# Deeper buffering of the scan's decay and state tiles, with a retuned interleave of delta, tail and prologue work

A Trainium2 kernel in raw Bass, reviewed for correctness before it was run.

## The reference

~~~python
import numpy as np
import jax
import jax.numpy as jnp
def _softmax(x, axis=-1):
    return jax.nn.softmax(x, axis=axis)
def _gelu(x):
    return jax.nn.gelu(x, approximate=True)
def _silu(x):
    return jax.nn.silu(x)
def _sigmoid(x):
    return jax.nn.sigmoid(x)
def _layernorm(x, axis=-1, eps=1e-05):
    m = jnp.mean(x, axis=axis, keepdims=True)
    v = jnp.var(x, axis=axis, keepdims=True)
    return (x - m) / jnp.sqrt(v + eps)
def _scatter_add(tgt, idx, src, axis=0):
    return tgt.at[idx].add(src)
def _segment_sum(src, seg, n):
    return jax.ops.segment_sum(src, seg, n)
kernel_name = 'mk_adaln_d1_jaxref_r4_9f0040'
def setup_inputs(seed: int=0):
    np.random.seed(seed)
    _w = jnp.asarray
    def _L0_attn_setup():
        import jax, jax.numpy as jnp
        import numpy as np
        D_INNER = 256
        STATE = 16
        DT_RANK = 64
        def _combine(carry, nxt):
            a1, b1 = carry
            a2, b2 = nxt
            return (a1 * a2, a2 * b1 + b2)
        key = jax.random.key(seed)
        k_u, k_x, k_dt, k_b = jax.random.split(key, 4)
        u = jax.random.normal(k_u, (2, 512, D_INNER), dtype=jnp.float32)
        A_log = jnp.broadcast_to(jnp.log(jnp.arange(1, STATE + 1, dtype=jnp.float32))[None, :], (D_INNER, STATE))
        W_x = jax.random.normal(k_x, (DT_RANK + 2 * STATE, D_INNER), dtype=jnp.float32) * 0.02
        W_dt = jax.random.normal(k_dt, (D_INNER, DT_RANK), dtype=jnp.float32) * 0.02
        dt_init = jnp.exp(jax.random.uniform(k_b, (D_INNER,), dtype=jnp.float32) * (np.log(0.1) - np.log(0.001)) + np.log(0.001))
        b_dt = dt_init + jnp.log(-jnp.expm1(-dt_init))
        D_param = jnp.ones((D_INNER,), dtype=jnp.float32)
        return {'u': u, 'A_log': A_log, 'W_x': W_x, 'W_dt': W_dt, 'b_dt': b_dt, 'D_param': D_param}
    _L0_attn_in = _L0_attn_setup()
    def _L0_ffn_setup():
        import jax, jax.numpy as jnp
        import numpy as np
        TOP_K = 2
        key = jax.random.key(seed)
        k1, k2, k3 = jax.random.split(key, 3)
        B, S, H, E = (4, 512, 256, 8)
        hidden_states = jax.random.normal(k1, (B, S, H), dtype=jnp.float32)
        Wg = jax.random.normal(k2, (H, E), dtype=jnp.float32) * H ** (-0.5)
        We = jax.random.normal(k3, (E, H, H), dtype=jnp.float32) * H ** (-0.5)
        be = jnp.zeros((E, H), dtype=jnp.float32)
        return {'hidden_states': hidden_states, 'Wg': Wg, 'We': We, 'be': be}
    _L0_ffn_in = _L0_ffn_setup()
    _L0_c = _w((lambda *s: np.random.randn(*s).astype(np.float32) * 0.05)(8, 256))
    _L0_wmod = _w((lambda *s: np.random.randn(*s).astype(np.float32) * 0.05)(256, 6 * 256) * 256 ** (-0.5))
    _d = {'L0_attn_u': _L0_attn_in['u'], 'L0_attn_A_log': _L0_attn_in['A_log'], 'L0_attn_W_x': _L0_attn_in['W_x'], 'L0_attn_W_dt': _L0_attn_in['W_dt'], 'L0_attn_b_dt': _L0_attn_in['b_dt'], 'L0_attn_D_param': _L0_attn_in['D_param'], 'L0_ffn_Wg': _L0_ffn_in['Wg'], 'L0_ffn_We': _L0_ffn_in['We'], 'L0_ffn_be': _L0_ffn_in['be'], 'L0_c': _L0_c, 'L0_wmod': _L0_wmod}
    _x0 = _d['L0_attn_u']
    _d['L0_attn_u'] = jax.random.normal(jax.random.fold_in(jax.random.key(seed), 1), (8, 1024, 256), dtype=_x0.dtype)
    del _x0
    return _d
def reference(L0_attn_u, L0_attn_A_log, L0_attn_W_x, L0_attn_W_dt, L0_attn_b_dt, L0_attn_D_param, L0_ffn_Wg, L0_ffn_We, L0_ffn_be, L0_c, L0_wmod):
    def _L0_attn_ref(u, A_log, W_x, W_dt, b_dt, D_param):
        import jax, jax.numpy as jnp
        import numpy as np
        D_INNER = 256
        STATE = 16
        DT_RANK = 64
        def _combine(carry, nxt):
            a1, b1 = carry
            a2, b2 = nxt
            return (a1 * a2, a2 * b1 + b2)
        N = A_log.shape[1]
        dt_rank = W_dt.shape[1]
        x_dbl = jnp.einsum('bld,ed->ble', u, W_x)
        dt_raw = x_dbl[..., :dt_rank]
        B_sel = x_dbl[..., dt_rank:dt_rank + N]
        C_sel = x_dbl[..., dt_rank + N:]
        dt = jax.nn.softplus(jnp.einsum('blr,dr->bld', dt_raw, W_dt) + b_dt)
        A = -jnp.exp(A_log)
        A_bar = jnp.exp(dt[..., None] * A)
        dB_u = (dt * u)[..., None] * B_sel[:, :, None, :]
        _, h = jax.lax.associative_scan(_combine, (A_bar, dB_u), axis=1)
        y = jnp.einsum('bldn,bln->bld', h, C_sel)
        return y + u * D_param
    def _L0_ffn_ref(hidden_states, Wg, We, be):
        import jax, jax.numpy as jnp
        import numpy as np
        TOP_K = 2
        B, S, H = hidden_states.shape
        T = B * S
        x = hidden_states.reshape(T, H)
        probs = jax.nn.softmax(x @ Wg, axis=-1)
        top_vals, top_idx = jax.lax.top_k(probs, TOP_K)
        gates = top_vals / jnp.sum(top_vals, axis=-1, keepdims=True)
        expert_out = jnp.einsum('th,ehd->etd', x, We) + be[:, None, :]
        tok = jnp.arange(T)[:, None]
        sel = expert_out[top_idx, tok, :]
        out = jnp.sum(gates[..., None] * sel, axis=1)
        return out.reshape(B, S, H)
    x = L0_attn_u
    mod = (_silu(L0_c) @ L0_wmod).reshape(L0_c.shape[0], 6, 1, -1)
    sa, ca, ga, sb, cb, gb = (mod[:, 0], mod[:, 1], mod[:, 2], mod[:, 3], mod[:, 4], mod[:, 5])
    ga = (2 * (ga >= 0) - 1) * jnp.maximum(jnp.abs(ga), 0.25)
    gb = (2 * (gb >= 0) - 1) * jnp.maximum(jnp.abs(gb), 0.25)
    h = _layernorm(x, axis=-1) * (1 + ca) + sa
    x = x + ga * _L0_attn_ref(h, L0_attn_A_log, L0_attn_W_x, L0_attn_W_dt, L0_attn_b_dt, L0_attn_D_param)
    h = _layernorm(x, axis=-1) * (1 + cb) + sb
    x = x + gb * _L0_ffn_ref(h, L0_ffn_Wg, L0_ffn_We, L0_ffn_be)
    return x
_drawn_inputs = setup_inputs
def setup_inputs(seed=0):
    import zlib
    import numpy as np
    out = dict(_drawn_inputs(seed))
    spreads = {'L0_attn_D_param': (1.0, 0.2), 'L0_ffn_be': (0.0, 0.448)}
    factors = {'L0_attn_A_log': 8.0, 'L0_attn_W_x': 5.976, 'L0_attn_W_dt': 8.0, 'L0_attn_b_dt': 7.774}
    for name, (base, spread) in spreads.items():
        noise = np.random.default_rng([zlib.crc32(name.encode()), seed]).standard_normal(out[name].shape)
        drawn = base * np.exp(spread * noise) if base else spread * noise
        out[name] = jnp.asarray(drawn.astype(out[name].dtype))
    for name, factor in factors.items():
        out[name] = (out[name] * factor).astype(out[name].dtype)
    return out
~~~

## The kernel before

This version passed the check below.

~~~python
from contextlib import ExitStack
import concourse.bass as bass
from concourse import mybir
ALU = mybir.AluOpType
ACT = mybir.ActivationFunctionType
AX = mybir.AxisListType
F32 = mybir.dt.float32
F32R = mybir.dt.float32r
NB, L, D, N, R, E = 8, 1024, 256, 16, 64, 8
P, BLK, CH = 128, 8, 512
EPS = 1e-5
SEM_MAX = 1500
class Queue:
    def __init__(self, ctx, nc, name):
        self.ctx, self.nc, self.name = ctx, nc, name
        self.items, self.n, self.k, self.sem = [], SEM_MAX, 0, None
    def do(self, fn, *after):
        if self.n >= SEM_MAX:
            self.sem = self.ctx.enter_context(self.nc.semaphore(f"{self.name}{self.k}"))
            self.k, self.n = self.k + 1, 0
        self.n += 1
        self.items.append((fn, after, self.sem, 1))
        return (self.sem, self.n)
    def dma(self, dst, src, sem, count, *after):
        self.items.append((lambda e: e.dma_start(dst, src), after, sem, 16))
        return (sem, 16 * count)
    def issue(self, eng):
        seen = {}
        for fn, after, sem, by in self.items:
            for s, v in after:
                if seen.get(id(s), 0) < v:
                    eng.wait_ge(s, v)
                    seen[id(s)] = v
            if fn is not None:
                fn(eng).then_inc(sem, by)
def adaln_block(nc, x, A_log, WxT, WdtT, b_dt, D_par, Wg, We, be, cT, wmod, out):
    with ExitStack() as ctx:
        def sb(name, shape, dt=F32):
            return ctx.enter_context(nc.sbuf_tensor(name, shape, dt))
        def sem(name):
            return ctx.enter_context(nc.semaphore(name))
        pe, act, dve, pool, sp = (Queue(ctx, nc, q) for q in ("pe", "act", "dve", "pool", "sp"))
        ps = ctx.enter_context(nc.psum_tensor("ps", [P, 8, CH], F32))
        BR, Y, MB = (0, 1, 2), (3, 4), (5, 6, 7)
        X = sb("X", [P, 3, BLK, D])
        xh = sb("xh", [P, BLK, D])
        hT = sb("hT", [P, 2, 2, L])
        h2T = sb("h2T", [P, 2, L])
        dt = sb("dt", [P, 2, L])
        dtu = sb("dtu", [P, 2, L])
        rows = sb("rows", [R + E, L])
        dtr, gT = rows[0:R], rows[R:R + E]
        S = sb("S", [P, 2, L], F32R)
        Cr = sb("Cr", [P, N, L])
        av = sb("av", [P, 3, CH])
        h = sb("h", [P, 4, L])
        sp_t = sb("sp_t", [P, 3, CH])
        identf = sb("identf", [P, P])
        selE = sb("selE", [P, 2 * N])
        sel = sb("sel", [P, 2 * N], F32R)
        wx = sb("wx", [P, 2, P])
        wrow = sb("wrow", [R + E, D])
        wdt, beb = wrow[0:R], wrow[R:R + E]
        we = sb("we", [P, 2, E, D])
        wg = sb("wg", [P, 2, E])
        wm = Cr[:, 0:3].rearrange("p n l -> p (n l)").rearrange("p (k m) -> p k m", k=2)
        cc = sb("cc", [P, 4, 2, NB])
        An = sb("An", [P, 3, 2, N])
        bd = sb("bd", [P, 2])
        Dp = sb("Dp", [P, 2])
        md = sb("md", [P, 6, 2, NB])
        mt = sb("mt", [P, 2, 2, NB])
        Dga = sb("Dga", [P, 2, NB])
        gbw = sb("gbw", [NB, 3, D])
        gbr = sb("gbr", [P, D])
        dga = sb("dga", [P, 2, 2, P])
        st = sb("st", [P, 2, BLK, 6])
        mv = sb("mv", [P, 2, BLK, 2])
        rs = sb("rs", [P, 2, 3, BLK])
        mhalf = sb("mhalf", [P, BLK])
        ga_t = sb("ga_t", [P, 7, BLK, E])
        gs = sb("gs", [P, 10, BLK])
        iw = sb("iw", [P, BLK, E])
        acc = sb("acc", [P, 2, D])
        s_x = [sem(f"s_x{i}") for i in range(3)]
        s_o = [sem(f"s_o{i}") for i in range(3)]
        s_w = sem("s_w")
        nw = 0
        def loadw(dst, src):
            nonlocal nw
            nw += 1
            return sp.dma(dst, src, s_w, nw)
        def load_x(b, *after):
            return sp.dma(X[:, b % 3], x[b].rearrange("(k p) d -> p k d", p=P), s_x[b % 3], b // 3 + 1, *after)
        ev_x = {0: load_x(0)}
        loadw(cc[:, 0], cT.rearrange("(k p) b -> p k b", p=P))
        loadw(wm, wmod.rearrange("(k p) m -> p k m", p=P))
        loadw(An[:, 0], A_log.rearrange("(k p) n -> p k n", p=P))
        loadw(bd[:], b_dt)
        loadw(Dp[:], D_par)
        wxv = WxT.rearrange("(k p) e -> p k e", p=P)
        loadw(wx[:, :, 0:96], wxv)
        loadw(wx[:, :, 96:128], wxv[:, :, 64:96])
        loadw(wdt, WdtT)
        loadw(wg[:], Wg.rearrange("(k p) e -> p k e", p=P))
        loadw(beb, be)
        loadw(we[:, 0], We[:, 0:P].rearrange("e p d -> p e d"))
        ev_w = loadw(we[:, 1], We[:, P:2 * P].rearrange("e p d -> p e d"))
        ev_x[1] = load_x(1)
        e = pool.do(lambda g: g.memset(identf[:], 0.0))
        ev_id = pool.do(lambda g: g.affine_select(out=identf[:], in_=identf[:], compare_op=ALU.not_equal, fill=1.0,
                                                  base=0, pattern=[[-1, P]], channel_multiplier=1), e)
        e = pool.do(lambda g: g.memset(selE[:], 0.0))
        for off in (64, 96):
            e = pool.do(lambda g, off=off: g.affine_select(out=selE[:], in_=selE[:], compare_op=ALU.not_equal,
                                                           fill=1.0, base=-off, pattern=[[-1, 2 * N]],
                                                           channel_multiplier=1), e)
        ev_sel = act.do(lambda g: g.activation(sel[:], selE[:], ACT.Copy), e)
        pool.do(lambda g: g.memset(mhalf[:], -0.5))
        for k in range(E):
            ev_c = pool.do(lambda g, k=k: g.memset(iw[:, :, k:k + 1], float(E - k)))
        e = act.do(lambda g: g.activation(An[:, 1], An[:, 0], ACT.Exp), ev_w)
        ev_A = dve.do(lambda g: g.tensor_scalar(An[:, 2], An[:, 1], -1.0, None, ALU.mult), e)
        e = act.do(lambda g: g.activation(cc[:, 1], cc[:, 0], ACT.Exp, scale=-1.0), ev_w)
        e = dve.do(lambda g: g.tensor_scalar(cc[:, 2], cc[:, 1], 1.0, None, ALU.add), e)
        e = dve.do(lambda g: g.reciprocal(cc[:, 3], cc[:, 2]), e)
        e = dve.do(lambda g: g.tensor_tensor(cc[:, 1], cc[:, 0], cc[:, 3], ALU.mult), e)
        for m in range(12):
            for k in range(2):
                ev = pe.do(lambda g, m=m, k=k: g.matmul(ps[:, MB[0], m * NB:(m + 1) * NB], wm[:, k, m * P:(m + 1) * P],
                                                        cc[:, 1, k, :], start=(k == 0), stop=(k == 1)), ev_w, e)
        ev_cs = e
        mdf = md[:].rearrange("p j h b -> p (j h b)")
        e = dve.do(lambda g: g.tensor_copy(mdf, ps[:, MB[0], 0:96]), ev)
        m_free = [e, e, e]
        for j in (1, 4):
            e = dve.do(lambda g, j=j: g.tensor_scalar(md[:, j], md[:, j], 1.0, None, ALU.add), e)
        e = dve.do(lambda g: g.scalar_tensor_tensor(out=mt[:, 0], in0=md[:, 2], scalar=-1.0, in1=md[:, 2],
                                                    op0=ALU.mult, op1=ALU.max), e)
        e = dve.do(lambda g: g.tensor_scalar(mt[:, 1], mt[:, 0], 0.25, None, ALU.max), e)
        e = dve.do(lambda g: g.tensor_scalar(mt[:, 0], md[:, 2], 0.0, 2.0, ALU.is_ge, ALU.mult), e)
        e = dve.do(lambda g: g.scalar_tensor_tensor(out=md[:, 2], in0=mt[:, 0], scalar=-1.0, in1=mt[:, 1],
                                                    op0=ALU.add, op1=ALU.mult), e)
        ev_md = dve.do(lambda g: g.tensor_tensor(Dga[:], md[:, 2], Dp[:].unsqueeze(2).to_broadcast([P, 2, NB]),
                                                 ALU.mult), e)
        for k in range(2):
            ev_wm = e = pe.do(lambda g, k=k: g.matmul(ps[0:NB, MB[1], 0:D], cc[:, 1, k, :], wm[:, k, 5 * D:6 * D],
                                                      start=(k == 0), stop=(k == 1)), ev_cs)
        m_free[1] = e = dve.do(lambda g: g.tensor_copy(gbw[:, 2], ps[0:NB, MB[1], 0:D]), e)
        e = dve.do(lambda g: g.scalar_tensor_tensor(out=gbw[:, 0], in0=gbw[:, 2], scalar=-1.0, in1=gbw[:, 2],
                                                    op0=ALU.mult, op1=ALU.max), e)
        e = dve.do(lambda g: g.tensor_scalar(gbw[:, 1], gbw[:, 0], 0.25, None, ALU.max), e)
        e = dve.do(lambda g: g.tensor_scalar(gbw[:, 0], gbw[:, 2], 0.0, 2.0, ALU.is_ge, ALU.mult), e)
        ev_gb = dve.do(lambda g: g.scalar_tensor_tensor(out=gbw[:, 2], in0=gbw[:, 0], scalar=-1.0, in1=gbw[:, 1],
                                                        op0=ALU.add, op1=ALU.mult), e)
        m_next = 0
        def take_m():
            nonlocal m_next
            while m_free[m_next] is None:
                m_next = (m_next + 1) % 3
            s = m_next
            m_next = (m_next + 1) % 3
            fr = m_free[s]
            m_free[s] = None
            return s, MB[s], fr
        def get_m():
            while sum(f is not None for f in m_free) < 2:
                yield 1
            return take_m()
        held, now, UB = set(), 0, 2 * N * 2
        tails, stage = set(), {"tail": "head"}
        def hold(what):
            while what in held:
                yield 1
            held.add(what)
        ev_hT, ev_S, ev_dt, ev_dtu, ev_dga = {}, {}, {}, {}, {}
        free_S, free_dt, free_xh = {}, {}, None
        def norm(src_ready, which, b, src, dst, dst_free):
            nonlocal free_xh
            w = which
            for k in range(BLK):
                dve.do(lambda g, k=k: g.bn_stats(st[:, w, k], src[:, k]), src_ready[k])
                yield
            for k in range(BLK):
                e = dve.do(lambda g, k=k: g.bn_aggr(mv[:, w, k], st[:, w, k]), (dve.sem, dve.n))
            e = dve.do(lambda g: g.tensor_scalar(rs[:, w, 0], mv[:, w, :, 1], EPS, None, ALU.add), e)
            e = pool.do(lambda g: g.tensor_tensor(rs[:, w, 1], rs[:, w, 0], mhalf[:], ALU.pow), e, ev_c)
            yield 4
            e = dve.do(lambda g: g.scalar_tensor_tensor(out=rs[:, w, 2], in0=mv[:, w, :, 0], scalar=-1.0,
                                                        in1=rs[:, w, 1], op0=ALU.mult, op1=ALU.mult), e)
            yield from hold("xh")
            first = free_xh
            ex = []
            for k in range(BLK):
                ex.append(act.do(lambda g, k=k: g.activation(xh[:, k], src[:, k], ACT.Identity,
                                                             bias=rs[:, w, 2, k:k + 1], scale=rs[:, w, 1, k:k + 1]),
                                 e, *([first] if first else [])))
                yield
            evs = {}
            while which == 0 and b >= 2 and b - 2 not in free_hT:
                yield 1
            if which == 0 and b >= 2:
                dst_free = [free_hT[b - 2]]
            for c in range(2):
                for hf in range(2):
                    s, bank, fr = yield from get_m()
                    for q in range(4):
                        k = 4 * c + q
                        e = pe.do(lambda g, k=k, q=q, hf=hf, bank=bank: g.transpose(
                            ps[:, bank, q * P:(q + 1) * P], xh[:, k, hf * P:(hf + 1) * P], identf[:]), ex[k], fr, ev_id)
                    free_xh = e
                    yield 1
                    evs[hf, c] = m_free[s] = act.do(
                        lambda g, hf=hf, c=c, bank=bank: g.activation(
                            dst[:, hf, c * CH:(c + 1) * CH], ps[:, bank], ACT.Identity,
                            bias=md[:, 3 * w, hf, b:b + 1], scale=md[:, 3 * w + 1, hf, b:b + 1]),
                        e, ev_md, *dst_free)
                    yield
            held.discard("xh")
            yield 1
            return evs
        free_hT, free_dga, free_spt = {}, {}, None
        free_dtr, ev_dtr = {}, {}
        def prologue(b):
            w = b % 2
            if b >= 2:
                while b >= 3 and b - 3 not in tails:
                    yield 1
                ev_x[b] = load_x(b, *([out_done[b - 3]] if b >= 3 else []))
                yield 5
            xs = X[:, b % 3]
            evs = yield from norm([ev_x[b]] * BLK, 0, b, xs, hT[:, w], [])
            ev_hT[b] = evs
            ev_dga[b] = {}
            for hf in range(2):
                ev_dga[b][hf] = dve.do(lambda g, hf=hf: g.tensor_scalar(dga[:, w, hf], identf[:], md[:, 2, hf, b:b + 1],
                                                                        None, ALU.mult), ev_id, ev_md,
                                       *([free_dga[b - 2]] if b >= 2 else []))
            ev_S[b], ev_dtr[b] = {}, {}
            for c in range(2):
                cs = slice(c * CH, (c + 1) * CH)
                s, bank, fr = yield from get_m()
                for k in range(2):
                    e = pe.do(lambda g, k=k, cs=cs, bank=bank: g.matmul(ps[:, bank], wx[:, k], hT[:, w, k, cs],
                                                                        start=(k == 0), stop=(k == 1)),
                              evs[k, c], fr, ev_w)
                    yield
                er = ev_dtr[b][c] = act.do(lambda g, cs=cs, bank=bank: g.activation(dtr[:, cs], ps[0:R, bank], ACT.Copy),
                                           e, *([free_dtr[c]] if c in free_dtr else []))
                e = act.do(lambda g, cs=cs, bank=bank: g.activation(S[R:P, w, cs], ps[R:P, bank], ACT.Copy), e,
                           *([free_S[b - 2]] if b >= 2 else []))
                ev_S[b][c] = m_free[s] = dve.do(
                    lambda g, cs=cs, bank=bank: g.tensor_tensor(S[96:P, w, cs], ps[96:P, bank],
                                                                S[96:P, w, cs].bitcast(F32), ALU.subtract), e, er)
                yield
            ev_dt[b], ev_dtu[b] = {}, {}
            while now < (b - 1) * UB + UB // 2:
                yield 1
            yield from delta(b, 0)
        def delta(b, hf):
            nonlocal free_spt
            w = b % 2
            yield from hold("spt")
            for c in range(2):
                cs = slice(c * CH, (c + 1) * CH)
                s, bank, fr = yield from get_m()
                e = free_dtr[c] = pe.do(lambda g, bank=bank, cs=cs: g.matmul(
                    ps[:, bank], wdt[:, hf * P:(hf + 1) * P], dtr[:, cs], start=True, stop=True), ev_dtr[b][c], fr)
                yield 1
                w0 = [free_spt] if free_spt else []
                e = act.do(lambda g, bank=bank: g.activation(sp_t[:, 0], ps[:, bank], ACT.Abs, bias=bd[:, hf:hf + 1]),
                           e, *w0)
                er2 = act.do(lambda g, bank=bank, cs=cs: g.activation(dt[:, hf, cs], ps[:, bank], ACT.Relu,
                                                                      bias=bd[:, hf:hf + 1]),
                             *([free_dt[hf]] if hf in free_dt else []))
                m_free[s] = er2
                yield
                e = act.do(lambda g: g.activation(sp_t[:, 1], sp_t[:, 0], ACT.Exp, scale=-1.0), e)
                e2 = act.do(lambda g: g.activation(sp_t[:, 2], sp_t[:, 1], ACT.Ln, bias=1.0), e)
                e = act.do(lambda g: g.activation(sp_t[:, 0], sp_t[:, 1], ACT.Identity, bias=1.0), e2)
                yield 3
                e = dve.do(lambda g: g.scalar_tensor_tensor(out=sp_t[:, 2], in0=sp_t[:, 0], scalar=-1.0,
                                                            in1=sp_t[:, 2], op0=ALU.add, op1=ALU.subtract), e)
                e = dve.do(lambda g: g.scalar_tensor_tensor(out=sp_t[:, 1], in0=sp_t[:, 2], scalar=-1.0,
                                                            in1=sp_t[:, 1], op0=ALU.mult, op1=ALU.add), e)
                e = dve.do(lambda g, cs=cs: g.tensor_tensor(dt[:, hf, cs], sp_t[:, 1], dt[:, hf, cs], ALU.add), e, er2)
                free_spt = ev_dt[b][hf, c] = e
                ev_dtu[b][hf, c] = dve.do(lambda g, cs=cs: g.tensor_tensor(
                    dtu[:, hf, cs], dt[:, hf, cs], hT[:, w, hf, cs], ALU.mult), e, ev_hT[b][hf, c])
                yield
            held.discard("spt")
        ev_z = {}
        out_done = {}
        acc_free = {}
        free_h2T, free_gT = None, None
        def tail(b):
            nonlocal free_h2T, free_gT
            yield from hold("tail")
            stage["tail"] = "head"
            xs = X[:, b % 3]
            ex2 = []
            for k in range(0, BLK, 2):
                s, bank, fr = yield from get_m()
                for q in range(2):
                    for hf in range(2):
                        e = pe.do(lambda g, k=k, q=q, hf=hf, bank=bank: g.transpose(
                            ps[:, bank, q * D + hf * P:q * D + (hf + 1) * P],
                            hT[:, b % 2, hf, (k + q) * P:(k + q + 1) * P], identf[:]), fr, ev_z[b][hf, k // 4])
                if k == BLK - 2:
                    free_hT[b] = e
                yield 1
                e = m_free[s] = dve.do(lambda g, k=k, bank=bank: g.tensor_tensor(
                    xs[:, k:k + 2].rearrange("p k d -> p (k d)"), ps[:, bank],
                    xs[:, k:k + 2].rearrange("p k d -> p (k d)"), ALU.add), e)
                ex2 += [e, e]
                yield
            evs = yield from norm(ex2, 1, b, xs, h2T, [free_h2T] if free_h2T else [])
            s, bank, fr = yield from get_m()
            for k in range(BLK):
                for hf in range(2):
                    e = pe.do(lambda g, k=k, hf=hf, bank=bank: g.matmul(
                        ps[:, bank, k * E:(k + 1) * E], h2T[:, hf, k * P:(k + 1) * P], wg[:, hf],
                        start=(hf == 0), stop=(hf == 1)), evs[hf, k // 4], fr)
                yield
            yield 1
            lg = ps[:, bank, 0:BLK * E].rearrange("p (k e) -> p k e", e=E)
            T = [ga_t[:, i] for i in range(7)]
            V = [gs[:, i] for i in range(10)]
            def bc(i):
                return V[i].unsqueeze(2).to_broadcast([P, BLK, E])
            def top1(e, src, j, w1, w2, oh):
                e = dve.do(lambda g: g.tensor_reduce(V[j], T[src], AX.X, ALU.max), e)
                e = dve.do(lambda g: g.tensor_tensor(T[w1], T[src], bc(j), ALU.is_equal), e)
                e = dve.do(lambda g: g.tensor_tensor(T[w2], T[w1], iw[:], ALU.mult), e, ev_c)
                e = dve.do(lambda g: g.tensor_reduce(V[j + 1], T[w2], AX.X, ALU.max), e)
                return dve.do(lambda g: g.tensor_tensor(T[oh], T[w2], bc(j + 1), ALU.is_equal), e)
            e = dve.do(lambda g: g.tensor_reduce(V[0], lg, AX.X, ALU.max), e)
            e = dve.do(lambda g: g.tensor_tensor(T[0], lg, bc(0), ALU.subtract), e)
            m_free[s] = e
            e = act.do(lambda g: g.activation(T[1], T[0], ACT.Exp), e)
            yield 2
            e = dve.do(lambda g: g.tensor_reduce(V[1], T[1], AX.X, ALU.add), e)
            e = dve.do(lambda g: g.reciprocal(V[2], V[1]), e)
            e = dve.do(lambda g: g.tensor_tensor(T[0], T[1], bc(2), ALU.mult), e)
            e = top1(e, 0, 3, 1, 2, 3)
            yield
            e = dve.do(lambda g: g.scalar_tensor_tensor(out=T[4], in0=T[3], scalar=-2.0, in1=T[0], op0=ALU.mult,
                                                        op1=ALU.add), e)
            e = top1(e, 4, 5, 1, 2, 5)
            yield
            e = dve.do(lambda g: g.tensor_tensor(T[1], T[3], T[5], ALU.add), e)
            e = dve.do(lambda g: g.tensor_tensor(V[7], V[3], V[5], ALU.add), e)
            e = dve.do(lambda g: g.reciprocal(V[8], V[7]), e)
            e = dve.do(lambda g: g.tensor_tensor(T[2], T[1], T[0], ALU.mult), e)
            eg = dve.do(lambda g: g.tensor_tensor(T[6], T[2], bc(8), ALU.mult), e, *([acc_free["g"]] if "g" in acc_free else []))
            G = T[6]
            egT = []
            for c in range(2):
                yield 2
                s, bank, fr = yield from get_m()
                for q in range(4):
                    k = 4 * c + q
                    e = pe.do(lambda g, k=k, q=q, bank=bank: g.transpose(ps[0:E, bank, q * P:(q + 1) * P], G[:, k],
                                                                         identf[:]), eg, fr)
                yield 1
                e = m_free[s] = act.do(lambda g, c=c, bank=bank: g.activation(
                    gT[:, c * CH:(c + 1) * CH], ps[0:E, bank], ACT.Copy), e, *([free_gT] if free_gT else []))
                egT.append(e)
            s, bank, fr = yield from get_m()
            e = pe.do(lambda g, bank=bank: g.matmul(ps[:, bank, 0:D], identf[0:NB, b:b + 1].to_broadcast([NB, P]),
                                                    gbw[:, 2], start=True, stop=True), ev_gb, fr)
            egb = m_free[s] = act.do(lambda g, bank=bank: g.activation(gbr[:], ps[:, bank, 0:D], ACT.Copy), e,
                                     *([acc_free["g"]] if "g" in acc_free else []))
            prev = egb
            def gate(k, q, s, bank, ready):
                nonlocal prev
                a = acc[:, k % 2]
                if q == 4:
                    e = m_free[s] = dve.do(lambda g: g.tensor_tensor(a, ps[:, bank, 0:D], a, ALU.add), ready, prev)
                    e = dve.do(lambda g: g.tensor_tensor(a, a, gbr[:], ALU.mult), e, egb)
                    e = dve.do(lambda g: g.tensor_tensor(xs[:, k], xs[:, k], a, ALU.add), e)
                    acc_free["g"] = e
                    if k % 4 == 3:
                        k0 = k - 3
                        out_done[b] = sp.dma(out[b, k0 * P:(k0 + 4) * P].rearrange("(k p) d -> p k d", p=P),
                                             xs[:, k0:k0 + 4], s_o[b % 3], 2 * (b // 3) + k // 4 + 1, e)
                    return
                for r in range(2):
                    ex = 2 * q + r
                    if ex == 0:
                        prev = dve.do(lambda g: g.tensor_scalar(a, ps[:, bank, 0:D], G[:, k, 0:1], None, ALU.mult),
                                      ready, eg)
                    else:
                        prev = dve.do(lambda g, r=r, ex=ex: g.scalar_tensor_tensor(
                            out=a, in0=ps[:, bank, r * D:(r + 1) * D], scalar=G[:, k, ex:ex + 1], in1=a,
                            op0=ALU.mult, op1=ALU.add), ready, prev)
                m_free[s] = prev
            stage["tail"] = "ffn"
            pending = None
            for k in range(BLK):
                for q in range(5):
                    s, bank, fr = yield from get_m()
                    if q < 4:
                        for hf in range(2):
                            e = pe.do(lambda g, k=k, q=q, hf=hf, bank=bank: g.matmul(
                                ps[:, bank], h2T[:, hf, k * P:(k + 1) * P],
                                we[:, hf, 2 * q:2 * q + 2].rearrange("p e d -> p (e d)"), start=(hf == 0),
                                stop=(hf == 1)), fr)
                            if hf == 0:
                                if pending:
                                    gate(*pending)
                                pending = None
                                yield
                        free_h2T = e
                    else:
                        e = pe.do(lambda g, k=k, bank=bank: g.matmul(ps[:, bank, 0:D], gT[:, k * P:(k + 1) * P], beb,
                                                                     start=True, stop=True), egT[k // 4], fr)
                        free_gT = e
                        gate(*pending)
                    pending = (k, q, s, bank, e)
                    yield
            yield
            gate(*pending)
            tails.add(b)
            held.discard("tail")
        br_free, a_free, h_free, cr_free, y_free = {}, {}, {}, {}, {}
        ev_br, ev_cr, ev_a, ev_bm, ev_h = {}, {}, {}, {}, {}
        def unit(i):
            b, r = divmod(i, UB)
            return b, r // (2 * N), r // 2 % N, r % 2
        def feed(i):
            b, hf, n, c = unit(i)
            cs, bk = slice(c * CH, (c + 1) * CH), BR[i % 3]
            ev_br[i] = pe.do(lambda g: g.matmul(ps[:, bk], sel[R:P, n:n + 1].to_broadcast([R, P]), S[R:P, b % 2, cs],
                                                start=True, stop=True),
                             ev_S[b][c], ev_sel, *([br_free[bk]] if bk in br_free else []))
            free_S[b] = ev_br[i]
            if hf == 0:
                s, bank, fr = take_m()
                e = pe.do(lambda g: g.matmul(ps[:, bank], sel[R:P, N + n:N + n + 1].to_broadcast([R, P]),
                                             S[R:P, b % 2, cs], start=True, stop=True), fr)
            ev_a[i] = act.do(lambda g: g.activation(av[:, i % 3], dt[:, hf, cs], ACT.Exp,
                                                    scale=An[:, 2, hf, n:n + 1]),
                             ev_dt[b][hf, c], ev_A, *([a_free[i % 3]] if i % 3 in a_free else []))
            free_dt[hf] = ev_a[i]
            if hf == 0:
                ev_cr[n, c] = m_free[s] = act.do(lambda g: g.activation(Cr[:, n, cs], ps[:, bank], ACT.Copy), e,
                                                 ev_wm, *([cr_free[n]] if n in cr_free else []))
        def times_b(i):
            b, hf, n, c = unit(i)
            cs, bk = slice(c * CH, (c + 1) * CH), BR[i % 3]
            ev_bm[i] = dve.do(lambda g: g.tensor_tensor(ps[:, bk], ps[:, bk], dtu[:, hf, cs], ALU.mult), ev_br[i],
                              ev_dtu[b][hf, c])
        def scan(i):
            b, hf, n, c = unit(i)
            cs, bk, slot = slice(c * CH, (c + 1) * CH), BR[i % 3], i // 2 % 4
            init = 0.0 if c == 0 else h[:, slot, CH - 1:CH]
            e = ev_h[i] = dve.do(lambda g: g.tensor_tensor_scan(h[:, slot, cs], av[:, i % 3], ps[:, bk], init,
                                                                ALU.mult, ALU.add), ev_bm[i], ev_a[i],
                                 *([h_free[slot]] if slot in h_free else []), *([ev_h[i - 1]] if c else []))
            br_free[bk] = a_free[i % 3] = e
        ev_sum = {}
        def times_c(i):
            b, hf, n, c = unit(i)
            slot, even = i // 2 % 4, (i // 2 - 1) % 4
            e = pool.do(lambda g: g.tensor_tensor(h[:, slot], h[:, slot], Cr[:, n], ALU.mult), ev_h[i],
                        ev_cr[n, 0], ev_cr[n, 1])
            if hf == 1:
                cr_free[n] = e
            if n % 2:
                ev_sum[i] = h_free[slot] = pool.do(lambda g: g.tensor_tensor(h[:, even], h[:, even], h[:, slot],
                                                                             ALU.add), e)
        def sums(i):
            b, hf, n, c = unit(i)
            w, even = b % 2, (i // 2 - 1) % 4
            for c in range(2):
                e = pe.do(lambda g, c=c: g.matmul(ps[:, Y[c]], dga[:, w, hf], h[:, even, c * CH:(c + 1) * CH],
                                                  start=(n == 1), stop=(n == N - 1)), ev_sum[i], ev_dga[b][hf],
                          *([y_free[c]] if c in y_free else []))
            h_free[even] = free_dga[b] = e
            if n == N - 1:
                return lambda: gated(b, hf, e)
        def gated(b, hf, e):
            for c in range(2):
                z = hT[:, b % 2, hf, c * CH:(c + 1) * CH]
                ev_z.setdefault(b, {})[hf, c] = y_free[c] = dve.do(lambda g, c=c, z=z: g.scalar_tensor_tensor(
                    out=z, in0=z, scalar=Dga[:, hf, b:b + 1], in1=ps[:, Y[c]], op0=ALU.mult, op1=ALU.add), e)
        work = []
        def background(i, quota, credit):
            while True:
                ready = [x for x in work if x[1] <= i and (
                    credit >= 1 if x[2] == "tail" and stage["tail"] == "ffn" else quota >= 1)]
                if not ready:
                    return credit
                x = ready[0]
                if x[2] == "tail" and stage["tail"] == "ffn" and x is first_tail():
                    credit -= 1
                else:
                    quota -= 1
                try:
                    x[1] = i + (next(x[0]) or 0)
                except StopIteration:
                    work.remove(x)
        def first_tail():
            return [x for x in work if x[2] == "tail"][0]
        def finish(pick=None):
            while work and (pick is None or pick in [x[2] for x in work]):
                for x in work:
                    x[1] = 0
                background(0, 8, 2)
            for x in work:
                x[1] = 0
        for _ in prologue(0):
            pass
        for _ in delta(0, 1):
            pass
        total = NB * UB
        late = {}
        feed(0)
        feed(1)
        times_b(0)
        QUOTA, RATE, credit = 3, 1.5, 0.0
        for i in range(total):
            b, hf, n, c = unit(i)
            now = i
            if i % UB == 0:
                if b >= 1:
                    work.append([delta(b, 1), i, "delta"])
                if b + 1 < NB:
                    work.append([prologue(b + 1), i + 4, "prologue"])
            if i % UB == 2 and b >= 1:
                work.append([tail(b - 1), i + 3, "tail"])
            if i % UB == UB // 2 - 3:
                finish("delta")
            if i % UB == UB - 3 and b + 1 < NB:
                finish("prologue")
            if i + 2 < total:
                feed(i + 2)
            if i + 1 < total:
                times_b(i + 1)
            scan(i)
            if c == 1:
                times_c(i)
                if n % 2:
                    late.setdefault(i + 4, []).append(lambda i=i: sums(i))
            for fn in late.pop(i, []):
                f = fn()
                if f:
                    late.setdefault(i + 1, []).append(f)
            credit = background(i, QUOTA, min(credit + RATE, 4))
        for k in sorted(late):
            for fn in late[k]:
                f = fn()
                if f:
                    f()
        finish()
        for _ in tail(NB - 1):
            pass
        for b in range(NB - 3, NB):
            sp.items.append((None, (out_done[b],), None, 0))
        block = ctx.enter_context(nc.Block())
        @block.sync
        def _(eng):
            sp.issue(eng)
        @block.gpsimd
        def _(eng):
            pool.issue(eng)
        @block.scalar
        def _(eng):
            eng.preload_act_table_set("natural_log_exp_and_others")
            act.issue(eng)
        @block.vector
        def _(eng):
            dve.issue(eng)
        @block.tensor
        def _(eng):
            pe.issue(eng)
def kernel(**inputs):
    import numpy as _np
    import concourse.bacc as _bacc
    from concourse import mybir as _mybir
    from concourse.bass_utils import run_bass_kernel_spmd as _run
    a = {k: _np.asarray(v) for k, v in inputs.items()}
    ins = {
        "x": a["L0_attn_u"],
        "A_log": a["L0_attn_A_log"],
        "WxT": a["L0_attn_W_x"].T,
        "WdtT": a["L0_attn_W_dt"].T,
        "b_dt": a["L0_attn_b_dt"].reshape(2, 128).T,
        "D_par": a["L0_attn_D_param"].reshape(2, 128).T,
        "Wg": a["L0_ffn_Wg"],
        "We": a["L0_ffn_We"],
        "be": a["L0_ffn_be"],
        "cT": a["L0_c"].T,
        "wmod": a["L0_wmod"],
    }
    nc = _bacc.Bacc("TRN2", target_bir_lowering=False, num_devices=1)
    arrays, args = {}, []
    for name, v in ins.items():
        v = _np.ascontiguousarray(v)
        arrays[f"in_{name}"] = v
        args.append(nc.dram_tensor(f"in_{name}", v.shape, _mybir.dt.from_np(v.dtype), kind="ExternalInput").ap())
    out = nc.dram_tensor("out_0", (NB, L, D), _mybir.dt.float32, kind="ExternalOutput").ap()
    adaln_block(nc, *args, out)
    r = _run(nc, [arrays], core_ids=[0])
    return r.results[0]["out_0"]
~~~

## The change

The change gives the selective scan more slack between engines. The decay tile `av` goes from three slots to four and the state tile `h` from four to `HS` = 6, so ScalarE and GpSimd can run further from VectorE. It also moves the second half of the first block's delta computation into the main loop as background work. The tail now starts at unit 4 and the prologue at unit `PRO` = 10, with a higher background quota and a faster credit rate for the expert phase.

~~~diff
--- before.py
+++ after.py
@@ -6,9 +6,9 @@
 AX = mybir.AxisListType
 F32 = mybir.dt.float32
 F32R = mybir.dt.float32r
 NB, L, D, N, R, E = 8, 1024, 256, 16, 64, 8
-P, BLK, CH = 128, 8, 512
+P, BLK, CH, HS = 128, 8, 512, 6
 EPS = 1e-5
 SEM_MAX = 1500
 class Queue:
     def __init__(self, ctx, nc, name):
@@ -51,10 +51,10 @@
         rows = sb("rows", [R + E, L])
         dtr, gT = rows[0:R], rows[R:R + E]
         S = sb("S", [P, 2, L], F32R)
         Cr = sb("Cr", [P, N, L])
-        av = sb("av", [P, 3, CH])
-        h = sb("h", [P, 4, L])
+        av = sb("av", [P, 4, CH])
+        h = sb("h", [P, HS, L])
         sp_t = sb("sp_t", [P, 3, CH])
         identf = sb("identf", [P, P])
         selE = sb("selE", [P, 2 * N])
         sel = sb("sel", [P, 2 * N], F32R)
@@ -438,11 +438,11 @@
             if hf == 0:
                 s, bank, fr = take_m()
                 e = pe.do(lambda g: g.matmul(ps[:, bank], sel[R:P, N + n:N + n + 1].to_broadcast([R, P]),
                                              S[R:P, b % 2, cs], start=True, stop=True), fr)
-            ev_a[i] = act.do(lambda g: g.activation(av[:, i % 3], dt[:, hf, cs], ACT.Exp,
+            ev_a[i] = act.do(lambda g: g.activation(av[:, i % 4], dt[:, hf, cs], ACT.Exp,
                                                     scale=An[:, 2, hf, n:n + 1]),
-                             ev_dt[b][hf, c], ev_A, *([a_free[i % 3]] if i % 3 in a_free else []))
+                             ev_dt[b][hf, c], ev_A, *([a_free[i % 4]] if i % 4 in a_free else []))
             free_dt[hf] = ev_a[i]
             if hf == 0:
                 ev_cr[n, c] = m_free[s] = act.do(lambda g: g.activation(Cr[:, n, cs], ps[:, bank], ACT.Copy), e,
                                                  ev_wm, *([cr_free[n]] if n in cr_free else []))
@@ -452,18 +452,18 @@
             ev_bm[i] = dve.do(lambda g: g.tensor_tensor(ps[:, bk], ps[:, bk], dtu[:, hf, cs], ALU.mult), ev_br[i],
                               ev_dtu[b][hf, c])
         def scan(i):
             b, hf, n, c = unit(i)
-            cs, bk, slot = slice(c * CH, (c + 1) * CH), BR[i % 3], i // 2 % 4
+            cs, bk, slot = slice(c * CH, (c + 1) * CH), BR[i % 3], i // 2 % HS
             init = 0.0 if c == 0 else h[:, slot, CH - 1:CH]
-            e = ev_h[i] = dve.do(lambda g: g.tensor_tensor_scan(h[:, slot, cs], av[:, i % 3], ps[:, bk], init,
+            e = ev_h[i] = dve.do(lambda g: g.tensor_tensor_scan(h[:, slot, cs], av[:, i % 4], ps[:, bk], init,
                                                                 ALU.mult, ALU.add), ev_bm[i], ev_a[i],
                                  *([h_free[slot]] if slot in h_free else []), *([ev_h[i - 1]] if c else []))
-            br_free[bk] = a_free[i % 3] = e
+            br_free[bk] = a_free[i % 4] = e
         ev_sum = {}
         def times_c(i):
             b, hf, n, c = unit(i)
-            slot, even = i // 2 % 4, (i // 2 - 1) % 4
+            slot, even = i // 2 % HS, (i // 2 - 1) % HS
             e = pool.do(lambda g: g.tensor_tensor(h[:, slot], h[:, slot], Cr[:, n], ALU.mult), ev_h[i],
                         ev_cr[n, 0], ev_cr[n, 1])
             if hf == 1:
                 cr_free[n] = e
@@ -471,9 +471,9 @@
                 ev_sum[i] = h_free[slot] = pool.do(lambda g: g.tensor_tensor(h[:, even], h[:, even], h[:, slot],
                                                                              ALU.add), e)
         def sums(i):
             b, hf, n, c = unit(i)
-            w, even = b % 2, (i // 2 - 1) % 4
+            w, even = b % 2, (i // 2 - 1) % HS
             for c in range(2):
                 e = pe.do(lambda g, c=c: g.matmul(ps[:, Y[c]], dga[:, w, hf], h[:, even, c * CH:(c + 1) * CH],
                                                   start=(n == 1), stop=(n == N - 1)), ev_sum[i], ev_dga[b][hf],
                           *([y_free[c]] if c in y_free else []))
@@ -511,26 +511,23 @@
             for x in work:
                 x[1] = 0
         for _ in prologue(0):
             pass
-        for _ in delta(0, 1):
-            pass
         total = NB * UB
         late = {}
         feed(0)
         feed(1)
         times_b(0)
-        QUOTA, RATE, credit = 3, 1.5, 0.0
+        QUOTA, RATE, PRO, credit = 5, 1.75, 10, 0.0
         for i in range(total):
             b, hf, n, c = unit(i)
             now = i
             if i % UB == 0:
-                if b >= 1:
-                    work.append([delta(b, 1), i, "delta"])
-                if b + 1 < NB:
-                    work.append([prologue(b + 1), i + 4, "prologue"])
-            if i % UB == 2 and b >= 1:
-                work.append([tail(b - 1), i + 3, "tail"])
+                work.append([delta(b, 1), i, "delta"])
+            if i % UB == 4 and b >= 1:
+                work.append([tail(b - 1), i, "tail"])
+            if i % UB == PRO and b + 1 < NB:
+                work.append([prologue(b + 1), i, "prologue"])
             if i % UB == UB // 2 - 3:
                 finish("delta")
             if i % UB == UB - 3 and b + 1 < NB:
                 finish("prologue")
~~~

## The check

The check is the build for the chip, then a run in the instruction-level simulator with its race detector on. The run must end, and the outputs must be finite and agree with the reference within bounds. The ways it can end:

A. it passes
B. a data race: two accesses to the same memory (SBUF, PSUM or DRAM) that nothing orders, a PSUM bank conflict among them
C. a semaphore race: a wait that different increments can meet, or an increment or clear that is not ordered with a wait and can change what the wait sees
D. deadlock or hang: instructions wait on each other for ever, whether the build finds the cycle, the simulator stops, or the run times out
E. NaN or inf turns up in an output or on the way
F. wrong values: finite, but they differ from the reference by more than the check allows
G. a read of memory that was never written or still holds another tile's data, or an access out of bounds
H. the build refuses the kernel: no space, an operand or instruction that the hardware rules do not allow, or a check of the builder such as low-precision accumulation
I. the chip stops the program with an error

## The review, before the run

**SBUF space, the largest risk.** Every `sb(...)` is entered on one ExitStack and lives to the end, so the sizes add up. A tensor with fewer than 128 partitions still reserves its bytes on all of them. Bytes per partition after the change:
- `Cr` 65536; `X` 24576; `h` 6·1024·4 = 24576; `hT` 16384; `we` 16384.
- `xh`, `h2T`, `dt`, `dtu`, `S` at 8192 each: 40960.
- `av` 4·512·4 = 8192; `sp_t` 6144; `rows` 4096; `gbw` 3072.
- `dga` 2048; `acc` 2048; `ga_t` 1792; `wx`, `wrow`, `gbr` 3072 together.
- The remaining small tensors: 3376.

The sum is 222256 bytes, about 217.0 KiB. Before the change it was 10240 less: 212016 bytes, 207.0 KiB.

The Trainium skill's page "SBUF — State Buffer" gives 224 KiB active per partition, of which about 208 KiB (212992 bytes) remains after the 16 KiB DMA-descriptor scratch. The old kernel fits with under 1 KiB to spare. The new one is over by 9264 bytes.

Nothing shrinks to pay for the 8192 bytes of `h` and 2048 of `av`. `Bacc("TRN2", target_bir_lowering=False, num_devices=1)` does not ask for a smaller scratch. The old layout also looks packed to this limit: `rows` and `wrow` each hold two tensors, and `wm` lies inside `Cr`. Only if the allocator hands out the whole 224 KiB (229376) does this build.

**`h` rotation.** `scan`, `times_c` and `sums` all use `HS`. 6 is even and `i // 2` is global, so `(i // 2 - 1) % HS` is still the even partner. For an odd pair ending at unit i, `sums(i)` is emitted at i+4. Its even slot is next scanned at i+9, so `h_free` is current. Safe.

**`av` rotation.** `feed(i+2)` writes `av[(i+2)%4]`, whose last reader is `scan(i-2)`. That scan is recorded in `a_free[i % 4]`. The BR banks still rotate by three under `br_free`. Safe.

**`dtr`, single-buffered.** `prologue(b+1)` overwrites it after `free_dtr[c]`, which is right only if `delta(b, 1)` has already emitted its matmuls. For b = 0, delta yields through units 0, 1, 4, 5 and 8. The prologue starts at 10 and reaches the `dtr` write near 22. Later prologues with a load add `yield 5`. Safe.

**`dt`/`dtu` second half.** `delta(b, 1)` starts at b·64, after `feed` and `times_b` of unit b·64−1. `finish("delta")` at unit 29 precedes `feed(32)`, emitted at 30. For b = 0, `free_dt` has no entry and none is needed. Safe.

**Tail at unit 4.** The last `sums` of a block runs at unit 3 of the next and queues `gated` for unit 4. `late.pop(i, [])` runs before `background`, so `ev_z` exists for the tail's first transpose. Safe.

**Generator locks.** A prologue may hold `xh` while waiting for `free_hT[b-2]`. The tail sets that in its head, before asking for `xh`. `get_m` always leaves one MB bank for `take_m` in `feed`. `delta(b, 1)` ends before `delta(b+1, 0)` wants `spt`. No livelock found.

**Semaphores.** Each wait names an event of an instruction emitted earlier, and each engine issues in emission order, so no cycle can form. DMA counts and `SEM_MAX` rollover are unchanged.

**`X`, `dga`, `S`, `h2T`, `gT`.** The guards (`out_done[b - 3]`, `free_dga`, `free_S`, `free_h2T`, `free_gT`) are unchanged. The later prologue start moves the reload of `X` later.

**Numerics.** The arithmetic, accumulation order and start/stop flags do not change.

The place that deserves the least trust is the pair `av = sb("av", [P, 4, CH])` and `h = sb("h", [P, HS, L])` against the SBUF budget. A later allocation, around `gbw` by running total, should find no room.

Chances: A 0.22, B 0.03, C 0.01, D 0.02, E 0.005, F 0.01, G 0.01, H 0.69, I 0.005.

Forecast: H.

## The result

The version was refused by the build.

~~~text
AssertionError: ran out of SBUF while allocating tensor gbw (dt.float32[8, 3, 256]); need 3072B, have 1824B (base=227520, top=229344)
  line 601, in kernel: adaln_block(nc, *args, out)
  line 74, in adaln_block: gbw = sb("gbw", [NB, 3, D])
  line 39, in sb: return ctx.enter_context(nc.sbuf_tensor(name, shape, dt))
~~~

## The repair

A later version passed the same check. Against the failing version:

~~~diff
--- before.py
+++ after.py
@@ -7,7 +7,7 @@
 F32 = mybir.dt.float32
 F32R = mybir.dt.float32r
 NB, L, D, N, R, E = 8, 1024, 256, 16, 64, 8
-P, BLK, CH, HS = 128, 8, 512, 6
+P, BLK, CH, HS, AS = 128, 8, 512, 5, 3
 EPS = 1e-5
 SEM_MAX = 1500
 class Queue:
@@ -52,7 +52,7 @@
         dtr, gT = rows[0:R], rows[R:R + E]
         S = sb("S", [P, 2, L], F32R)
         Cr = sb("Cr", [P, N, L])
-        av = sb("av", [P, 4, CH])
+        av = sb("av", [P, AS, CH])
         h = sb("h", [P, HS, L])
         sp_t = sb("sp_t", [P, 3, CH])
         identf = sb("identf", [P, P])
@@ -71,17 +71,17 @@
         md = sb("md", [P, 6, 2, NB])
         mt = sb("mt", [P, 2, 2, NB])
         Dga = sb("Dga", [P, 2, NB])
-        gbw = sb("gbw", [NB, 3, D])
+        gbw = sb("gbw", [NB, D])
         gbr = sb("gbr", [P, D])
         dga = sb("dga", [P, 2, 2, P])
-        st = sb("st", [P, 2, BLK, 6])
+        st = sb("st", [P, BLK, 6])
         mv = sb("mv", [P, 2, BLK, 2])
         rs = sb("rs", [P, 2, 3, BLK])
         mhalf = sb("mhalf", [P, BLK])
-        ga_t = sb("ga_t", [P, 7, BLK, E])
+        ga_t = sb("ga_t", [P, 6, BLK, E])
         gs = sb("gs", [P, 10, BLK])
         iw = sb("iw", [P, BLK, E])
-        acc = sb("acc", [P, 2, D])
+        acc = sb("acc", [P, D])
         s_x = [sem(f"s_x{i}") for i in range(3)]
         s_o = [sem(f"s_o{i}") for i in range(3)]
         s_w = sem("s_w")
@@ -146,12 +146,12 @@
         for k in range(2):
             ev_wm = e = pe.do(lambda g, k=k: g.matmul(ps[0:NB, MB[1], 0:D], cc[:, 1, k, :], wm[:, k, 5 * D:6 * D],
                                                       start=(k == 0), stop=(k == 1)), ev_cs)
-        m_free[1] = e = dve.do(lambda g: g.tensor_copy(gbw[:, 2], ps[0:NB, MB[1], 0:D]), e)
-        e = dve.do(lambda g: g.scalar_tensor_tensor(out=gbw[:, 0], in0=gbw[:, 2], scalar=-1.0, in1=gbw[:, 2],
+        m_free[1] = e = dve.do(lambda g: g.tensor_copy(gbw[:], ps[0:NB, MB[1], 0:D]), e)
+        e = dve.do(lambda g: g.scalar_tensor_tensor(out=acc[0:NB], in0=gbw[:], scalar=-1.0, in1=gbw[:],
                                                     op0=ALU.mult, op1=ALU.max), e)
-        e = dve.do(lambda g: g.tensor_scalar(gbw[:, 1], gbw[:, 0], 0.25, None, ALU.max), e)
-        e = dve.do(lambda g: g.tensor_scalar(gbw[:, 0], gbw[:, 2], 0.0, 2.0, ALU.is_ge, ALU.mult), e)
-        ev_gb = dve.do(lambda g: g.scalar_tensor_tensor(out=gbw[:, 2], in0=gbw[:, 0], scalar=-1.0, in1=gbw[:, 1],
+        e = dve.do(lambda g: g.tensor_scalar(gbr[0:NB], acc[0:NB], 0.25, None, ALU.max), e)
+        e = dve.do(lambda g: g.tensor_scalar(acc[0:NB], gbw[:], 0.0, 2.0, ALU.is_ge, ALU.mult), e)
+        ev_gb = dve.do(lambda g: g.scalar_tensor_tensor(out=gbw[:], in0=acc[0:NB], scalar=-1.0, in1=gbr[0:NB],
                                                         op0=ALU.add, op1=ALU.mult), e)
         m_next = 0
         def take_m():
@@ -179,10 +179,10 @@
             nonlocal free_xh
             w = which
             for k in range(BLK):
-                dve.do(lambda g, k=k: g.bn_stats(st[:, w, k], src[:, k]), src_ready[k])
+                dve.do(lambda g, k=k: g.bn_stats(st[:, k], src[:, k]), src_ready[k])
                 yield
             for k in range(BLK):
-                e = dve.do(lambda g, k=k: g.bn_aggr(mv[:, w, k], st[:, w, k]), (dve.sem, dve.n))
+                e = dve.do(lambda g, k=k: g.bn_aggr(mv[:, w, k], st[:, k]), (dve.sem, dve.n))
             e = dve.do(lambda g: g.tensor_scalar(rs[:, w, 0], mv[:, w, :, 1], EPS, None, ALU.add), e)
             e = pool.do(lambda g: g.tensor_tensor(rs[:, w, 1], rs[:, w, 0], mhalf[:], ALU.pow), e, ev_c)
             yield 4
@@ -324,7 +324,7 @@
                 yield
             yield 1
             lg = ps[:, bank, 0:BLK * E].rearrange("p (k e) -> p k e", e=E)
-            T = [ga_t[:, i] for i in range(7)]
+            T = [ga_t[:, i] for i in range(6)]
             V = [gs[:, i] for i in range(10)]
             def bc(i):
                 return V[i].unsqueeze(2).to_broadcast([P, BLK, E])
@@ -352,8 +352,8 @@
             e = dve.do(lambda g: g.tensor_tensor(V[7], V[3], V[5], ALU.add), e)
             e = dve.do(lambda g: g.reciprocal(V[8], V[7]), e)
             e = dve.do(lambda g: g.tensor_tensor(T[2], T[1], T[0], ALU.mult), e)
-            eg = dve.do(lambda g: g.tensor_tensor(T[6], T[2], bc(8), ALU.mult), e, *([acc_free["g"]] if "g" in acc_free else []))
-            G = T[6]
+            eg = dve.do(lambda g: g.tensor_tensor(T[4], T[2], bc(8), ALU.mult), e, *([acc_free["g"]] if "g" in acc_free else []))
+            G = T[4]
             egT = []
             for c in range(2):
                 yield 2
@@ -368,18 +368,18 @@
                 egT.append(e)
             s, bank, fr = yield from get_m()
             e = pe.do(lambda g, bank=bank: g.matmul(ps[:, bank, 0:D], identf[0:NB, b:b + 1].to_broadcast([NB, P]),
-                                                    gbw[:, 2], start=True, stop=True), ev_gb, fr)
+                                                    gbw[:], start=True, stop=True), ev_gb, fr)
             egb = m_free[s] = act.do(lambda g, bank=bank: g.activation(gbr[:], ps[:, bank, 0:D], ACT.Copy), e,
                                      *([acc_free["g"]] if "g" in acc_free else []))
             prev = egb
             def gate(k, q, s, bank, ready):
                 nonlocal prev
-                a = acc[:, k % 2]
+                a = acc[:]
                 if q == 4:
                     e = m_free[s] = dve.do(lambda g: g.tensor_tensor(a, ps[:, bank, 0:D], a, ALU.add), ready, prev)
                     e = dve.do(lambda g: g.tensor_tensor(a, a, gbr[:], ALU.mult), e, egb)
                     e = dve.do(lambda g: g.tensor_tensor(xs[:, k], xs[:, k], a, ALU.add), e)
-                    acc_free["g"] = e
+                    acc_free["g"] = prev = e
                     if k % 4 == 3:
                         k0 = k - 3
                         out_done[b] = sp.dma(out[b, k0 * P:(k0 + 4) * P].rearrange("(k p) d -> p k d", p=P),
@@ -389,7 +389,7 @@
                     ex = 2 * q + r
                     if ex == 0:
                         prev = dve.do(lambda g: g.tensor_scalar(a, ps[:, bank, 0:D], G[:, k, 0:1], None, ALU.mult),
-                                      ready, eg)
+                                      ready, eg, prev)
                     else:
                         prev = dve.do(lambda g, r=r, ex=ex: g.scalar_tensor_tensor(
                             out=a, in0=ps[:, bank, r * D:(r + 1) * D], scalar=G[:, k, ex:ex + 1], in1=a,
@@ -439,9 +439,9 @@
                 s, bank, fr = take_m()
                 e = pe.do(lambda g: g.matmul(ps[:, bank], sel[R:P, N + n:N + n + 1].to_broadcast([R, P]),
                                              S[R:P, b % 2, cs], start=True, stop=True), fr)
-            ev_a[i] = act.do(lambda g: g.activation(av[:, i % 4], dt[:, hf, cs], ACT.Exp,
+            ev_a[i] = act.do(lambda g: g.activation(av[:, i % AS], dt[:, hf, cs], ACT.Exp,
                                                     scale=An[:, 2, hf, n:n + 1]),
-                             ev_dt[b][hf, c], ev_A, *([a_free[i % 4]] if i % 4 in a_free else []))
+                             ev_dt[b][hf, c], ev_A, *([a_free[i % AS]] if i % AS in a_free else []))
             free_dt[hf] = ev_a[i]
             if hf == 0:
                 ev_cr[n, c] = m_free[s] = act.do(lambda g: g.activation(Cr[:, n, cs], ps[:, bank], ACT.Copy), e,
@@ -455,10 +455,10 @@
             b, hf, n, c = unit(i)
             cs, bk, slot = slice(c * CH, (c + 1) * CH), BR[i % 3], i // 2 % HS
             init = 0.0 if c == 0 else h[:, slot, CH - 1:CH]
-            e = ev_h[i] = dve.do(lambda g: g.tensor_tensor_scan(h[:, slot, cs], av[:, i % 4], ps[:, bk], init,
+            e = ev_h[i] = dve.do(lambda g: g.tensor_tensor_scan(h[:, slot, cs], av[:, i % AS], ps[:, bk], init,
                                                                 ALU.mult, ALU.add), ev_bm[i], ev_a[i],
                                  *([h_free[slot]] if slot in h_free else []), *([ev_h[i - 1]] if c else []))
-            br_free[bk] = a_free[i % 4] = e
+            br_free[bk] = a_free[i % AS] = e
         ev_sum = {}
         def times_c(i):
             b, hf, n, c = unit(i)
~~~

## Which parts matter

Each of these was run through the same check:

- only the part of the repair at lines 10 to 55 (from `P, BLK, CH, HS = 128, 8, 512, 6`) of the failing version: was refused by the build ("AssertionError: ran out of SBUF while allocating tensor ga_t (dt.float32[128, 7, 8, 8]); need 1792B, have 1088B (base=228256, top=229344) /   line 601, in kernel: adaln_block(nc, *args, out) /   line 81, in adaln_block: ga_t = sb("ga_t", [P, 7, BLK, E])")
- only the part of the repair at lines 74 to 84 (from `gbw = sb("gbw", [NB, 3, D])`) of the failing version: was refused by the build ("AssertionError: ran out of SBUF while allocating tensor gbr (dt.float32[128, 256]); need 1024B, have 800B (base=228544, top=229344) /   line 601, in kernel: adaln_block(nc, *args, out) /   line 75, in adaln_block: gbr = sb("gbr", [P, D])")
- the repair without its part at lines 74 to 84 (from `gbw = sb("gbw", [NB, 3, D])`) of the failing version: was refused by the build ("AssertionError: ran out of SBUF while allocating tensor ga_t (dt.float32[128, 7, 8, 8]); need 1792B, have 1088B (base=228256, top=229344) /   line 601, in kernel: adaln_block(nc, *args, out) /   line 81, in adaln_block: ga_t = sb("ga_t", [P, 7, BLK, E])")
- the repair without its part at lines 149 to 327 (from `m_free[1] = e = dve.do(lambda g: g.tensor_copy(gbw[:, 2], ps[0:NB, MB[`) of the failing version: was refused by the build ("IndexError: index 6 for dimension 1 is out of range [0, 6) for [128, 6, 8, 8]. Note bass does not support negative indexing. /   line 601, in kernel: adaln_block(nc, *args, out) /   line 547, in adaln_block: credit = background(i, QUOTA, min(credit + RATE, 4))")
- the repair without its part at lines 355 to 371 (from `eg = dve.do(lambda g: g.tensor_tensor(T[6], T[2], bc(8), ALU.mult), e,`) of the failing version: was refused by the build ("IndexError: list index out of range /   line 601, in kernel: adaln_block(nc, *args, out) /   line 547, in adaln_block: credit = background(i, QUOTA, min(credit + RATE, 4))")
- the repair without its part at lines 377 to 382 (from `a = acc[:, k % 2]`) of the failing version: was refused by the build ("AssertionError: tensor_scalar free size mismatch: AP[0] has 1 elements per partition, AP[1] has 256 elements per partition /   line 569, in adaln_block: @block.vector /   line 571, in _: dve.issue(eng)")

## Why

**The fault.** Two declarations grow and nothing shrinks to pay for them:
- `av = sb("av", [P, 4, CH])` goes from 6144 to 8192 bytes per partition.
- `h = sb("h", [P, HS, L])` with `HS` = 6 goes from 16384 to 24576.

That is 10240 bytes more. `sb` enters each tensor on one ExitStack, so all stay allocated at once.

**The arithmetic.** Take the tensors in code order and round the two 8-byte ones, `bd` and `Dp`, up to 32 bytes. Everything before `gbw` then takes 211008 bytes. The message gives `base=227520`, so allocation began at 16512. That is 16 KiB plus 128 bytes, which fits the DMA-descriptor scratch with a small remainder; this origin is inferred, not printed.

From 227520 to `top=229344` there are 1824 bytes. `gbw` is `[8, 3, 256]` in fp32 and needs 3072: it has only 8 partitions, but its free size counts in full. `gbw` is merely the tensor at which the space gives out.

Continuing the sum, the tensors from `gbw` to `acc` take 11296, so the layout would end at 238816, 9472 past the top. By the same sum the old kernel ended at 228576, with 768 bytes to spare, so neither enlargement fitted even alone.

**The repair.** Two parts free the space:
- Lines 10 to 55 set `HS` to 5 and `av` back to three slots, saving 6144.
- Lines 74 to 84 shrink `gbw` by 2048, `acc` by 1024, `ga_t` by 256 and `st` by 192, saving 3520.

Together they save 9664, and the layout ends at 229152, 192 bytes below the top.

The runs show that neither part is enough. The first alone stops at `ga_t` with `base=228256`. The second alone stops at `gbr` with `base=228544`. Both addresses match this sum to the byte. The whole repair without lines 74 to 84 stops at the same `ga_t`.

This cures the fault: the tensors really fit. It does so partly by giving back the fourth `av` slot and one of the two new `h` slots.

**Lines that follow from the shrinking.** The other parts free nothing; they fit the code to the smaller tensors:
- Lines 149 to 327 move `gbw`'s scratch into `acc` and `gbr`, drop the `w` index of `st`, and make `T` six entries. Without them the build ends in "index 6 for dimension 1 is out of range".
- Lines 355 to 371 put the gates in `T[4]`. Without them: "list index out of range".
- Lines 377 to 382 use the single `acc`, and `acc_free["g"] = prev = e` carries its last read forward. Without them: "free size mismatch".
- `ready, eg, prev` makes the first write of the single `acc` wait for the previous row's last use. A repair without it is not run.
- The `% AS` edits keep the index in step with three slots. A repair without them is not run.

**Unrelated lines.** The schedule changes (`QUOTA`, `RATE`, `PRO`, the moved `delta(b, 1)`) remain in the passing version and use no SBUF.

**Not settled.** The failing version never ran, so its six-slot and four-slot rotations were not tested. In the repair, both uses of `norm` share `st`, and no `hold` covers the `bn_stats` loop. That they do not overlap there rests on the schedule that passed.

## On a chip

No program was built, so nothing reached a chip. The limit is real all the same: the layout would end at byte 238816, beyond the 229376 (224 KiB) that the Trainium skill's page "SBUF — State Buffer" gives as active on trn2, with an unbacked address hole above. The tensors alone, about 222300 bytes, would fit in 224 KiB only by taking the space that page reserves for DMA descriptors.

## The review in hindsight

The review was right, in letter and in cause. The deciding step was to add up every `sb(...)` per partition, count the tensors with few partitions in full, and compare with "about 208 KiB (212992 bytes)" instead of the bare 224 KiB. Its sum of 222256 would have passed against 224 KiB.

It also placed the failure: "around `gbw` by running total" is where the build stopped. Its overrun of 9264 bytes is 208 below the 9472 that the addresses imply. 48 of those are the padding of `bd` and `Dp`, and 160 are the slightly smaller usable window. Neither affects the verdict.

The check on the old kernel, "under 1 KiB to spare", was the strongest support: a version known to build left 768 bytes by a sum from the tool's addresses, and the change added 10240.

One small flaw lies elsewhere. In the `h` rotation the review says "6 is even and `i // 2` is global, so `(i // 2 - 1) % HS` is still the even partner". Evenness is not needed: the expression names the previous pair's slot for any `HS`, and the repaired kernel passes with 5.

## What to carry to other kernels

When a change adds slots to an on-chip buffer, add up all live tensors per partition before and after, and compare with what is left once the DMA-descriptor scratch is taken out, about 208 KiB on trn2 rather than 224. Count a tensor with few partitions at its full free size. The tensor named in the out-of-space message is only the first one that did not fit; total the rest of the layout to learn how much must be freed, since a saving that clears the named tensor may just move the refusal to a later one.
